# A change to a kernel

A Trainium2 kernel in Tile for eight cores. Each change is traced through the code before it is run; then its result is given, and at the end why.

## The inputs

From the reference program:

~~~python
kernel_name = 'mk_early_fusion_d1_tok_img1024_r4_550f61'
~~~

The reference program's inputs, by name, type and shape, before any split over the cores:

~~~text
x: bfloat16 [16, 3, 256, 256]
txt: bfloat16 [16, 128, 256]
L0_tok_scharr: bfloat16 [2, 1, 3, 3]
L0_attn_qkv_w: bfloat16 [768, 256]
L0_attn_qkv_b: bfloat16 [768]
L0_attn_proj_w: bfloat16 [256, 256]
L0_attn_proj_b: bfloat16 [256]
L0_ffn_gate_w: bfloat16 [8, 256]
L0_ffn_gate_b: bfloat16 [8]
L0_ffn_w1: bfloat16 [8, 256, 352]
L0_ffn_b1: bfloat16 [8, 352]
L0_ffn_w3: bfloat16 [8, 256, 352]
L0_ffn_b3: bfloat16 [8, 352]
L0_ffn_w2: bfloat16 [8, 352, 256]
L0_ffn_b2: bfloat16 [8, 256]
L0_ffn_sw1: bfloat16 [256, 352]
L0_ffn_sb1: bfloat16 [352]
L0_ffn_sw3: bfloat16 [256, 352]
L0_ffn_sb3: bfloat16 [352]
L0_ffn_sw2: bfloat16 [352, 256]
L0_ffn_sb2: bfloat16 [256]
~~~

## The kernel

This version passes the check below.

~~~python
import math
import numpy as np
import ml_dtypes
import concourse.bass as bass
from concourse import mybir
BF = mybir.dt.bfloat16
F32 = mybir.dt.float32
FR = mybir.dt.float32r
AF = mybir.ActivationFunctionType
OP = mybir.AluOpType
AX = mybir.AxisListType
SHARD = ("core_a", "core_b", "hbm")
E, D, H, HEADS = 8, 256, 352, 16
HT = [(0, 128), (128, 128), (256, 96)]
SLOPES = [(2.0 ** -0.5) ** k for k in range(1, 17)]
GRAY = (0.2989, 0.587, 0.114)
def input_shard_spec():
    return {"x": (SHARD, None, None, None), "txt": (SHARD, None, None)}
def _consts():
    bf = ml_dtypes.bfloat16
    p = np.arange(128)
    ident = np.eye(128, dtype=np.float32)
    eu = (p[None, :] == p[:, None] + 1).astype(np.float32)
    el = (p[None, :] == p[:, None] - 1).astype(np.float32)
    par = (p // 16) % 2
    sel = np.zeros((128, 8 * 128), np.float32)
    for e in range(8):
        sel[e, e * 128:(e + 1) * 128] = 1.0
    cb = np.concatenate([ident, eu, el, sel], axis=1).astype(bf)
    c = np.arange(192)
    rel = (p[:, None] - c[None, :]).astype(np.float32)
    ok = (rel <= 0) & (rel > -64)
    relm = np.where(ok, rel, -30000.0).astype(np.float32)
    masks = np.stack([1.0 - par, par], axis=1).astype(np.float32)
    cf = np.concatenate([relm, masks, ident], axis=1).astype(np.float32)
    return cb, cf
def kernel(tc, ins, outs):
    nc = tc.nc
    out = outs[0]
    cb_np, cf_np = _consts()
    cb_d = nc.inline_tensor(cb_np, name="cb")
    cf_d = nc.inline_tensor(cf_np, name="cf")
    with (
        tc.sbuf_pool(name="const", bufs=1) as cp,
        tc.sbuf_pool(name="work", bufs=2) as wp,
        tc.psum_pool(name="ps", bufs=6) as pp,
        tc.psum_pool(name="acc", bufs=1) as ap_,
    ):
        def ps(dtype=F32, cols=512):
            return pp.tile([128, cols], dtype, name="ps", tag="ps")
        epst = cp.tile([128, 1], F32, name="epst")
        nc.gpsimd.memset(epst[:], 1e-5)
        nc.scalar.preload_act_table_set("natural_log_exp_and_others")
        sc = cp.tile([128, 18], BF, name="sc")
        nc.scalar.dma_start(sc[:], ins["L0_tok_scharr"][:, :, :, :].rearrange("a b c d -> (a b c d)").partition_broadcast(128))
        cb = cp.tile([128, cb_np.shape[1]], BF, name="cbt")
        nc.sync.dma_start(cb[:], cb_d[:, :])
        xin = cp.tile([128, 2, 3, 512], BF, name="xin")
        for b in range(2):
            nc.sync.dma_start(xin[:, b], ins["x"][b].rearrange("c (p t) w -> p c (t w)", t=2))
        cf = cp.tile([128, cf_np.shape[1]], F32, name="cft")
        nc.scalar.dma_start(cf[:], cf_d[:, :])
        txt = cp.tile([128, 2, 256], BF, name="txt")
        nc.scalar.dma_start(txt[:], ins["txt"][:, :, :].rearrange("b p d -> p b d"))
        qkvw = cp.tile([128, 6, 256], BF, name="qkvw")
        nc.scalar.dma_start(qkvw[:], ins["L0_attn_qkv_w"][:, :].rearrange("(o p) d -> p o d", p=128))
        qkvb = cp.tile([6, 128], BF, name="qkvb")
        nc.scalar.dma_start(qkvb[:], ins["L0_attn_qkv_b"][:].rearrange("(o p) -> o p", p=128))
        bvb = cp.tile([128, 256], BF, name="bvb")
        nc.sync.dma_start(bvb[:], ins["L0_attn_qkv_b"][512:768].partition_broadcast(128))
        projw = cp.tile([128, 2, 256], BF, name="projw")
        nc.sync.dma_start(projw[:], ins["L0_attn_proj_w"][:, :].rearrange("(o p) d -> p o d", p=128))
        pbb = cp.tile([128, 256], BF, name="pbb")
        nc.sync.dma_start(pbb[:], ins["L0_attn_proj_b"][:].partition_broadcast(128))
        gatew = cp.tile([8, 256], BF, name="gatew")
        nc.sync.dma_start(gatew[:], ins["L0_ffn_gate_w"][:, :])
        gbb = cp.tile([128, 8], BF, name="gbb")
        nc.sync.dma_start(gbb[:], ins["L0_ffn_gate_b"][:].partition_broadcast(128))
        bias = cp.tile([18, 352], BF, name="bias")
        nc.sync.dma_start(bias[0:8], ins["L0_ffn_b1"][:, :])
        nc.sync.dma_start(bias[8:16], ins["L0_ffn_b3"][:, :])
        nc.sync.dma_start(bias[16:17], ins["L0_ffn_sb1"][:].unsqueeze(0))
        nc.sync.dma_start(bias[17:18], ins["L0_ffn_sb3"][:].unsqueeze(0))
        b2a = cp.tile([9, 256], BF, name="b2a")
        nc.sync.dma_start(b2a[0:8], ins["L0_ffn_b2"][:, :])
        nc.sync.dma_start(b2a[8:9], ins["L0_ffn_sb2"][:].unsqueeze(0))
        w1 = cp.tile([128, 9, 2, 352], BF, name="w1")
        w3 = cp.tile([128, 9, 2, 352], BF, name="w3")
        w2 = cp.tile([128, 9, 3, 256], BF, name="w2")
        nc.sync.dma_start(w1[:, 8], ins["L0_ffn_sw1"][:, :].rearrange("(c p) h -> p c h", p=128))
        nc.sync.dma_start(w3[:, 8], ins["L0_ffn_sw3"][:, :].rearrange("(c p) h -> p c h", p=128))
        nc.sync.dma_start(w2[:, 8, 0:2], ins["L0_ffn_sw2"][0:256, :].rearrange("(c p) d -> p c d", p=128))
        nc.sync.dma_start(w2[0:96, 8, 2], ins["L0_ffn_sw2"][256:352, :])
        for e0 in range(0, 8, 2):
            nc.sync.dma_start(w1[:, e0:e0 + 2], ins["L0_ffn_w1"][e0:e0 + 2].rearrange("e (c p) h -> p e c h", p=128))
            nc.sync.dma_start(w3[:, e0:e0 + 2], ins["L0_ffn_w3"][e0:e0 + 2].rearrange("e (c p) h -> p e c h", p=128))
            for e in (e0, e0 + 1):
                nc.sync.dma_start(w2[:, e, 0:2], ins["L0_ffn_w2"][e, 0:256].rearrange("(c p) d -> p c d", p=128))
            nc.sync.dma_start(w2[0:96, e0:e0 + 2, 2], ins["L0_ffn_w2"][e0:e0 + 2, 256:352].rearrange("e p d -> p e d"))
        ident, eu, el = cb[:, 0:128], cb[:, 128:256], cb[:, 256:384]
        sel = cb[0:8, 384:384 + 1024].rearrange("p (e m) -> p e m", e=8)
        relm, msk, identf = cf[:, 0:192], cf[:, 192:194], cf[:, 194:322]
        s3 = cp.tile([128, 2, 3, 3], BF, name="s3")
        nc.vector.tensor_scalar(s3[:].rearrange("p a b c -> p (a b c)"), sc[:], 0.5, None, OP.mult)
        mats = cp.tile([128, 3, 6, 128], FR, name="mats")
        tmpm = wp.tile([128, 2, 6, 128], F32, name="tmpm", tag="P", bufs=1)
        def bm(eng, dst, m, i):
            eng.tensor_tensor(
                dst.rearrange("p (a b) m -> p a b m", a=2),
                m.unsqueeze(1).unsqueeze(1).broadcast_to([128, 2, 3, 128]),
                s3[:, :, i, :].unsqueeze(3).broadcast_to([128, 2, 3, 128]),
                OP.mult)
        bm(nc.vector, mats[:, 0], ident, 1)
        bm(nc.vector, mats[:, 1], ident, 2)
        bm(nc.gpsimd, tmpm[:, 0], eu, 0)
        bm(nc.vector, mats[:, 2], ident, 0)
        bm(nc.gpsimd, tmpm[:, 1], el, 2)
        nc.vector.tensor_tensor(mats[:, 1], mats[:, 1], tmpm[:, 0], OP.add)
        nc.vector.tensor_tensor(mats[:, 2], mats[:, 2], tmpm[:, 1], OP.add)
        W = cp.tile([128, HEADS, 192], BF, name="W")
        for h in range(HEADS):
            nc.scalar.activation(W[:, h], relm, AF.Exp, scale=float(SLOPES[h]))
        wT = cp.tile([128, 2, 768], BF, name="wT")
        for c in range(2):
            t = ps(BF, 1024)
            for o in range(6):
                nc.tensor.transpose(t[:, o * 128:(o + 1) * 128], qkvw[:, o, c * 128:(c + 1) * 128], ident)
            nc.scalar.copy(wT[:, c], t[:, 0:768])
        pT = cp.tile([128, 2, 256], BF, name="pT")
        t = ps(BF, 1024)
        for c in range(2):
            for o in range(2):
                nc.tensor.transpose(t[:, c * 256 + o * 128:c * 256 + (o + 1) * 128], projw[:, o, c * 128:(c + 1) * 128], ident)
        nc.scalar.copy(pT[:].rearrange("p c o -> p (c o)"), t[:, 0:512])
        t = ps(BF, 1024)
        gT = cp.tile([128, 2, 8], FR, name="gT")
        qb = cp.tile([128, 6], F32, name="qb")
        bT = cp.tile([128, 3, 18], F32, name="bT")
        for c in range(2):
            nc.tensor.transpose(t[:, c * 8:(c + 1) * 8], gatew[:, c * 128:(c + 1) * 128], ident[0:8, 0:8])
        nc.tensor.transpose(t[:, 16:22], qkvb[:, :], ident[0:6, 0:6])
        for j, (o, n) in enumerate(HT):
            nc.tensor.transpose(t[0:n, 32 + 18 * j:50 + 18 * j], bias[:, o:o + n], ident[0:18, 0:18])
        nc.vector.tensor_copy(gT[:].rearrange("p c e -> p (c e)"), t[:, 0:16])
        nc.vector.tensor_copy(qb[:], t[:, 16:22])
        nc.vector.tensor_copy(bT[:, 0:2].rearrange("p c e -> p (c e)"), t[:, 32:68])
        nc.vector.tensor_copy(bT[0:96, 2], t[0:96, 68:86])
        gray = cp.tile([128, 2, 2, 258], FR, name="gray")
        nc.gpsimd.memset(gray[:, :, :, 0:1].bitcast(F32), 0.0)
        nc.gpsimd.memset(gray[:, :, :, 257:258].bitcast(F32), 0.0)
        hres = cp.tile([128, 2, 3, 256], F32, name="hres")
        for b in range(2):
            g0 = wp.tile([128, 512], F32, name="g0", bufs=1)
            nc.scalar.mul(g0[:], xin[:, b, 0], GRAY[0])
            g1 = wp.tile([128, 512], F32, name="g1", bufs=1)
            nc.vector.scalar_tensor_tensor(g1[:], xin[:, b, 1], GRAY[1], g0[:], OP.mult, OP.add)
            nc.vector.scalar_tensor_tensor(
                gray[:, b, :, 1:257], xin[:, b, 2].rearrange("p (t w) -> p t w", t=2), GRAY[2],
                g1[:].rearrange("p (t w) -> p t w", t=2), OP.mult, OP.add)
            for po in range(2):
                cv = ps()
                first = True
                for c in range(2):
                    for pi in range(2):
                        kind = 0 if pi == po else (1 if po == 0 else 2)
                        for dj in range(3):
                            nc.tensor.matmul(cv[:, c * 256:(c + 1) * 256], mats[:, kind, c * 3 + dj],
                                             gray[:, b, pi, dj:dj + 256], start=first,
                                             stop=(pi == 1 and dj == 2), skip_group_check=True)
                            first = False
                nc.vector.tensor_reduce(hres[:, b, po], cv[:].rearrange("p (c w) -> p w c", c=2), AX.X, OP.add,
                                        apply_absolute_value=True)
            nc.gpsimd.tensor_copy(hres[:, b, 2], txt[:, b])
        def layernorm(src, dst, tag):
            st = wp.tile([128, 3, 6], F32, name="st" + tag, tag="st")
            mv = wp.tile([128, 3, 2], F32, name="mv" + tag, tag="mv")
            for t_ in range(3):
                nc.vector.bn_stats(st[:, t_], src[:, t_])
                nc.vector.bn_aggr(mv[:, t_], st[:, t_])
            rs = wp.tile([128, 3], F32, name="rs" + tag, tag="rs")
            nc.scalar.activation(rs[:], mv[:, :, 1], AF.Ln, bias=epst[:, 0:1])
            nc.scalar.activation(rs[:], rs[:], AF.Exp, scale=-0.5)
            for t_ in range(3):
                nc.vector.tensor_scalar(dst[:, t_], src[:, t_], mv[:, t_, 0:1], rs[:, t_:t_ + 1], OP.subtract, OP.mult)
        h2 = cp.tile([128, 2, 3, 256], F32, name="h2")
        xn2T = cp.tile([128, 2, 2, 384], BF, name="xn2T")
        rwT = cp.tile([9, 2, 384], BF, name="rwT")
        nc.vector.memset(rwT[:], 1.0)
        rwb = cp.tile([128, 2, 8, 384], BF, name="rwb")
        last_exp = None
        for b in range(2):
            xn = wp.tile([128, 3, 256], BF, name="xn")
            layernorm(hres[:, b], xn, "a")
            hpb = wp.tile([128, 3, 256], F32, name="hpb", bufs=1)
            nc.gpsimd.tensor_tensor(hpb[:], hres[:, b], pbb[:].unsqueeze(1).broadcast_to([128, 3, 256]), OP.add)
            xnT = wp.tile([128, 2, 384], BF, name="xnT")
            for c in range(2):
                t = ps(BF, 1024)
                for k in range(3):
                    nc.tensor.transpose(t[:, k * 128:(k + 1) * 128], xn[:, k, c * 128:(c + 1) * 128], ident)
                nc.vector.tensor_copy(xnT[:, c, 0:256].rearrange("p (m o) -> p o m", o=2),
                                      t[:, 0:256].rearrange("p (o m) -> p o m", o=2))
                nc.scalar.copy(xnT[:, c, 256:384], t[:, 256:384])
            qT = wp.tile([128, 2, 384], BF, name="qT")
            kEO = wp.tile([128, 2, 2, 384], BF, name="kEO")
            va = wp.tile([128, 3, 16, 17], BF, name="va")
            for o in range(4):
                t = ps()
                for c in range(2):
                    nc.tensor.matmul(t[:, 0:384], wT[:, c, o * 128:(o + 1) * 128], xnT[:, c], start=(c == 0), stop=(c == 1))
                if o < 2:
                    nc.scalar.activation(qT[:, o], t[:, 0:384], AF.Identity, bias=qb[:, o:o + 1])
                else:
                    for e in range(2):
                        nc.vector.tensor_scalar(kEO[:, e, o - 2], t[:, 0:384], qb[:, o:o + 1], msk[:, e:e + 1], OP.add, OP.mult)
            nc.gpsimd.memset(va[:, :, :, 16:17], 1.0)
            for k in range(3):
                t = ps()
                for c in range(2):
                    nc.tensor.matmul(t[:, 0:256], xnT[:, c, k * 128:(k + 1) * 128], wT[:, c, 512:768], start=(c == 0), stop=(c == 1))
                nc.vector.tensor_tensor(va[:, k, :, 0:16], t[:, 0:256].rearrange("p (h d) -> p h d", h=16),
                                        bvb[:].rearrange("p (h d) -> p h d", h=16), OP.add)
            P = wp.tile([128, 16, 512], BF, name="P", bufs=1)
            KT = [(0, 0, 192), (128, 192, 192), (256, 384, 128)]
            for e in range(2):
                for ct in range(2):
                    ts = [ps() for g in range(4)]
                    for k0, col, n in KT:
                        for g in range(4):
                            r = slice(32 * g, 32 * g + 32)
                            nc.tensor.matmul(ts[g][:, col:col + n], kEO[r, e, ct, k0:k0 + 128], qT[r, ct, k0:k0 + n],
                                             start=(col == 0), stop=(col == 384), skip_group_check=True)
                    for g in range(4):
                        h = ct * 8 + 2 * g + e
                        ex = wp.tile([128, 512], BF, name="ex", bufs=3)
                        last_exp = nc.scalar.activation(ex[:], ts[g][:], AF.Exp, scale=0.25)
                        nc.vector.tensor_tensor(
                            P[:, h, 0:384].rearrange("p (a n) -> p a n", a=2), ex[:, 0:384].rearrange("p (a n) -> p a n", a=2),
                            W[:, h].unsqueeze(1).broadcast_to([128, 2, 192]), OP.mult)
                        nc.vector.tensor_tensor(P[:, h, 384:512], ex[:, 384:512], W[:, h, 0:128], OP.mult)
            O = wp.tile([128, 3, 256], BF, name="O")
            ov = [ps() for k in range(3)]
            for k in range(3):
                for h in range(16):
                    nc.tensor.matmul(ov[k][:, h * 17:h * 17 + 17], P[:, h, KT[k][1]:KT[k][1] + 128], va[:, k, h],
                                     start=(h == 0), stop=(k == 0), skip_group_check=True)
            for k in range(1, 3):
                for h in range(16):
                    c0 = KT[k - 1][1] + 128
                    nc.tensor.matmul(ov[k][0:64, h * 17:h * 17 + 17], P[:, h, c0:c0 + 64], va[:, k - 1, h],
                                     start=False, stop=True, skip_group_check=True)
            rc = wp.tile([128, 3, 16], F32, name="rc")
            for k in range(3):
                o3 = ov[k][:, 0:272].rearrange("p (h d) -> p h d", h=16)
                nc.vector.reciprocal(rc[:, k], o3[:, :, 16])
                nc.vector.tensor_tensor(O[:, k].rearrange("p (h d) -> p h d", h=16), o3[:, :, 0:16],
                                        rc[:, k].unsqueeze(2).broadcast_to([128, 16, 16]), OP.mult)
            OT = wp.tile([128, 2, 384], BF, name="OT")
            for c in range(2):
                t = ps(BF, 1024)
                for k in range(3):
                    nc.tensor.transpose(t[:, k * 128:(k + 1) * 128], O[:, k, c * 128:(c + 1) * 128], ident)
                nc.vector.tensor_copy(OT[:, c], t[:, 0:384])
            for k in range(3):
                t = ps()
                for c in range(2):
                    lt = OT[:, c, 256:384] if k == 2 else OT[:, c, 0:256].rearrange("p (m o) -> p o m", o=2)[:, k]
                    nc.tensor.matmul(t[:, 0:256], lt, pT[:, c], start=(c == 0), stop=(c == 1))
                nc.vector.tensor_tensor(h2[:, b, k], t[:, 0:256], hpb[:, k], OP.add)
            xn2 = wp.tile([128, 3, 256], F32, name="xn2", bufs=1)
            xn2R = wp.tile([128, 2, 384], FR, name="xn2R", bufs=1)
            layernorm(h2[:, b], xn2, "b")
            for c in range(2):
                t = ps()
                for k in range(3):
                    nc.tensor.transpose(t[:, k * 128:(k + 1) * 128], xn2[:, k, c * 128:(c + 1) * 128], identf)
                nc.vector.tensor_copy(xn2R[:, c], t[:, 0:384])
                nc.scalar.copy(xn2T[:, b, c], t[:, 0:384])
            t = ps()
            for k in range(3):
                for c in range(2):
                    nc.tensor.matmul(t[:, k * 8:k * 8 + 8], xn2R[:, c, k * 128:(k + 1) * 128], gT[:, c],
                                     start=(k == 0 and c == 0), stop=(c == 1), skip_group_check=True)
            lg = t[:, 0:24].rearrange("p (k e) -> p k e", k=3)
            mx = wp.tile([128, 3], F32, name="mx")
            nc.vector.tensor_reduce(mx[:], lg, AX.X, OP.max)
            sb = wp.tile([128, 3, 8], F32, name="sb")
            nc.vector.tensor_tensor(sb[:], lg, mx[:].unsqueeze(2).broadcast_to([128, 3, 8]), OP.subtract)
            nc.scalar.activation(sb[:], sb[:], AF.Exp)
            sm = wp.tile([128, 3], F32, name="sm")
            nc.vector.tensor_reduce(sm[:], sb[:], AX.X, OP.add)
            nc.vector.reciprocal(sm[:], sm[:])
            nc.vector.tensor_tensor(sb[:], sb[:], sm[:].unsqueeze(2).broadcast_to([128, 3, 8]), OP.mult)
            bi = wp.tile([128, 3, 8], F32, name="bi")
            nc.vector.tensor_tensor(bi[:], sb[:], gbb[:].unsqueeze(1).broadcast_to([128, 3, 8]), OP.add)
            m8 = wp.tile([128, 3, 8], F32, name="m8")
            for k in range(3):
                nc.vector.max(m8[:, k], bi[:, k])
            nc.vector.tensor_tensor(bi[:], bi[:], m8[:, :, 1:2].broadcast_to([128, 3, 8]), OP.is_ge)
            rw = wp.tile([128, 3, 8], BF, name="rw")
            nc.vector.tensor_tensor(rw[:], sb[:], bi[:], OP.mult)
            t = ps(BF, 1024)
            for k in range(3):
                nc.tensor.transpose(t[0:8, k * 128:(k + 1) * 128], rw[:, k], ident)
            nc.vector.tensor_copy(rwT[0:8, b], t[0:8, 0:384])
            for e in range(8):
                t = ps()
                nc.tensor.matmul(t[:, 0:384], sel[:, e], rwT[0:8, b], start=True, stop=True)
                nc.scalar.copy(rwb[:, b, e], t[:, 0:384])
        every = cp.tile([128, 8, 2, 768], BF, name="every")
        mine = cp.tile([128, 2, 768], BF, name="mine")
        first_silu = True
        for b in range(2):
            accA = ap_.tile([128, 512], F32, name="accA")
            accB = ap_.tile([128, 256], F32, name="accB")
            acc = [accA[:, 0:256], accA[:, 256:512], accB[:]]
            for k in range(3):
                nc.tensor.matmul(acc[k], rwT[:, b, k * 128:(k + 1) * 128], b2a[:], start=(k != 1), stop=False, skip_group_check=True)
            for e in [8] + list(range(8)):
                i1 = 16 if e == 8 else e
                i3 = 17 if e == 8 else 8 + e
                for j, (o, n) in enumerate(HT):
                    A1, A3 = ps(), ps()
                    for c in range(2):
                        nc.tensor.matmul(A3[0:n, 0:384], w3[:, e, c, o:o + n], xn2T[:, b, c], start=(c == 0), stop=(c == 1))
                    for c in range(2):
                        nc.tensor.matmul(A1[0:n, 0:384], w1[:, e, c, o:o + n], xn2T[:, b, c], start=(c == 0), stop=(c == 1))
                    u3 = wp.tile([128, 384], BF, name="u3", bufs=4)
                    nc.scalar.activation(u3[0:n], A3[0:n, 0:384], AF.Identity, bias=bT[0:n, j, i3:i3 + 1])
                    u = wp.tile([128, 384], BF, name="u", bufs=4)
                    nc.vector.scalar_tensor_tensor(u[0:n], A1[0:n, 0:384], bT[0:n, j, i1:i1 + 1], u3[0:n], OP.add, OP.mult)
                    s = wp.tile([128, 384], BF, name="s", bufs=4)
                    si = nc.scalar.activation(s[0:n], u[0:n], AF.Silu)
                    if first_silu:
                        first_silu = False
                        tc.add_manual_dep(si.ins, last_exp.ins.name, mybir.DependencyInfo(mybir.DependencyClass.NoSync, mybir.DependencyReason.DATA), reason="table order")
                    if e < 8:
                        hh = wp.tile([128, 384], BF, name="hh", bufs=4)
                        nc.vector.tensor_tensor(hh[0:n], s[0:n], rwb[0:n, b, e], OP.mult)
                    else:
                        hh = s
                    for k in range(3):
                        nc.tensor.matmul(acc[k], hh[0:n, k * 128:(k + 1) * 128], w2[0:n, e, j], start=False,
                                         stop=(e == 7 and j == 2), skip_group_check=True)
            for k in range(3):
                nc.vector.tensor_tensor(mine[:, b, k * 256:(k + 1) * 256], acc[k], h2[:, b, k], OP.add)
        ev = [every[:, :, b] for b in range(2)]
        with tc.collective(replica_groups=[list(range(8))], shared_outs=[every[:]], sems=2) as cc:
            incs = []
            for b in range(2):
                incs.append(cc.remote_dma_broadcast_einops(every[:, :, b], mine[:, b], remote_sem=cc.sems[b], repeat="R p f -> S p R f"))
            for b in range(2):
                cc.wait_inc(cc.sems[b], incs[b], acquire=[every[:, :, b]])
        for r in range(8):
            for b in range(2):
                q = nc.sync if (r + b) % 2 == 0 else nc.scalar
                q.dma_start(out[2 * r + b, 0:256].rearrange("(p t) d -> p (t d)", t=2), every[:, r, b, 0:512])
                q.dma_start(out[2 * r + b, 256:384], every[:, r, b, 512:768])
~~~

## The check

Each version is built for the chip and then run in the instruction-level simulator with its race detector on. The run must end, and the outputs must be finite and agree with the reference within bounds. A version can fail by a data race, a semaphore race, a deadlock, NaN or inf, wrong values, a read of memory that it has not written, or a refusal by the build. The simulator fills memory that was never written with NaN and refuses most reads of bytes that still belong to an earlier tile. Tile gives a tile its slot at its first write; tiles of one tag take their slots in the order in which the code first writes them, while other ready work may be reordered; a deadlock over slots is found when the kernel is built.

## Change 1, to the kernel above

~~~diff
--- before.py
+++ after.py
@@ -3,15 +3,23 @@
 import ml_dtypes
 import concourse.bass as bass
 from concourse import mybir
+from concourse.dve_ops import TENSOR_TENSOR_REDUCE
 BF = mybir.dt.bfloat16
 F32 = mybir.dt.float32
 FR = mybir.dt.float32r
+F16 = mybir.dt.float16
+I32 = mybir.dt.int32
+U16 = mybir.dt.uint16
+U32 = mybir.dt.uint32
 AF = mybir.ActivationFunctionType
 OP = mybir.AluOpType
 AX = mybir.AxisListType
 SHARD = ("core_a", "core_b", "hbm")
 E, D, H, HEADS = 8, 256, 352, 16
-HT = [(0, 128), (128, 128), (256, 96)]
+HT = [(0, 128), (128, 128), (224, 128)]
+CAP = 384
+PITCH = 392
+ROUND16 = 1.5 * 2.0 ** 27
 SLOPES = [(2.0 ** -0.5) ** k for k in range(1, 17)]
 GRAY = (0.2989, 0.587, 0.114)
 def input_shard_spec():
@@ -23,21 +31,26 @@
     eu = (p[None, :] == p[:, None] + 1).astype(np.float32)
     el = (p[None, :] == p[:, None] - 1).astype(np.float32)
     par = (p // 16) % 2
-    sel = np.zeros((128, 8 * 128), np.float32)
-    for e in range(8):
-        sel[e, e * 128:(e + 1) * 128] = 1.0
-    cb = np.concatenate([ident, eu, el, sel], axis=1).astype(bf)
+    before = (p[:, None] < p[None, :]).astype(np.float32)
+    cb = np.concatenate([ident, eu, el, before, np.ones((128, 128))], axis=1).astype(bf)
+    ch = np.concatenate([np.tile(p % 16, (128, 1)), np.tile(16 * np.arange(192), (128, 1))], axis=1).astype(np.float16)
     c = np.arange(192)
     rel = (p[:, None] - c[None, :]).astype(np.float32)
     ok = (rel <= 0) & (rel > -64)
     relm = np.where(ok, rel, -30000.0).astype(np.float32)
     masks = np.stack([1.0 - par, par], axis=1).astype(np.float32)
-    cf = np.concatenate([relm, masks, ident], axis=1).astype(np.float32)
-    return cb, cf
+    low = (p[:, None] % 16 == p[None, :] % 16).astype(np.float32)
+    high = 2.0 * (p[:, None] // 16 == np.arange(8)[None, :])
+    tok = 2.0 * (p[:, None] + 128 * np.arange(3)[None, :])
+    base = np.tile(CAP * np.arange(8), (128, 1))
+    iota8 = np.tile(np.arange(8), (128, 1))
+    cf = np.concatenate([relm, masks, ident, low, high, tok, base, iota8], axis=1).astype(np.float32)
+    return cb, cf, ch
 def kernel(tc, ins, outs):
     nc = tc.nc
     out = outs[0]
-    cb_np, cf_np = _consts()
+    cb_np, cf_np, ch_np = _consts()
+    ch_d = nc.inline_tensor(ch_np, name="ch")
     cb_d = nc.inline_tensor(cb_np, name="cb")
     cf_d = nc.inline_tensor(cf_np, name="cf")
     with (
@@ -60,6 +73,8 @@
             nc.sync.dma_start(xin[:, b], ins["x"][b].rearrange("c (p t) w -> p c (t w)", t=2))
         cf = cp.tile([128, cf_np.shape[1]], F32, name="cft")
         nc.scalar.dma_start(cf[:], cf_d[:, :])
+        ch = cp.tile([128, 320], F16, name="cht")
+        nc.scalar.dma_start(ch[:], ch_d[:, :])
         txt = cp.tile([128, 2, 256], BF, name="txt")
         nc.scalar.dma_start(txt[:], ins["txt"][:, :, :].rearrange("b p d -> p b d"))
         qkvw = cp.tile([128, 6, 256], BF, name="qkvw")
@@ -90,15 +105,19 @@
         nc.sync.dma_start(w1[:, 8], ins["L0_ffn_sw1"][:, :].rearrange("(c p) h -> p c h", p=128))
         nc.sync.dma_start(w3[:, 8], ins["L0_ffn_sw3"][:, :].rearrange("(c p) h -> p c h", p=128))
         nc.sync.dma_start(w2[:, 8, 0:2], ins["L0_ffn_sw2"][0:256, :].rearrange("(c p) d -> p c d", p=128))
-        nc.sync.dma_start(w2[0:96, 8, 2], ins["L0_ffn_sw2"][256:352, :])
+        nc.gpsimd.memset(w2[0:32, :, 2], 0.0)
+        nc.sync.dma_start(w2[32:128, 8, 2], ins["L0_ffn_sw2"][256:352, :])
         for e0 in range(0, 8, 2):
             nc.sync.dma_start(w1[:, e0:e0 + 2], ins["L0_ffn_w1"][e0:e0 + 2].rearrange("e (c p) h -> p e c h", p=128))
             nc.sync.dma_start(w3[:, e0:e0 + 2], ins["L0_ffn_w3"][e0:e0 + 2].rearrange("e (c p) h -> p e c h", p=128))
             for e in (e0, e0 + 1):
                 nc.sync.dma_start(w2[:, e, 0:2], ins["L0_ffn_w2"][e, 0:256].rearrange("(c p) d -> p c d", p=128))
-            nc.sync.dma_start(w2[0:96, e0:e0 + 2, 2], ins["L0_ffn_w2"][e0:e0 + 2, 256:352].rearrange("e p d -> p e d"))
+            nc.sync.dma_start(w2[32:128, e0:e0 + 2, 2], ins["L0_ffn_w2"][e0:e0 + 2, 256:352].rearrange("e p d -> p e d"))
         ident, eu, el = cb[:, 0:128], cb[:, 128:256], cb[:, 256:384]
-        sel = cb[0:8, 384:384 + 1024].rearrange("p (e m) -> p e m", e=8)
+        before, ones = cb[:, 384:512], cb[:, 512:640]
+        iota16, iotahi = ch[:, 0:128], ch[:, 128:320]
+        low, high, tok = cf[:, 322:450], cf[:, 450:458], cf[:, 458:461]
+        base8, iota8 = cf[:, 461:469], cf[:, 469:477]
         relm, msk, identf = cf[:, 0:192], cf[:, 192:194], cf[:, 194:322]
         s3 = cp.tile([128, 2, 3, 3], BF, name="s3")
         nc.vector.tensor_scalar(s3[:].rearrange("p a b c -> p (a b c)"), sc[:], 0.5, None, OP.mult)
@@ -143,8 +162,7 @@
             nc.tensor.transpose(t[0:n, 32 + 18 * j:50 + 18 * j], bias[:, o:o + n], ident[0:18, 0:18])
         nc.vector.tensor_copy(gT[:].rearrange("p c e -> p (c e)"), t[:, 0:16])
         nc.vector.tensor_copy(qb[:], t[:, 16:22])
-        nc.vector.tensor_copy(bT[:, 0:2].rearrange("p c e -> p (c e)"), t[:, 32:68])
-        nc.vector.tensor_copy(bT[0:96, 2], t[0:96, 68:86])
+        nc.vector.tensor_copy(bT[:].rearrange("p c e -> p (c e)"), t[:, 32:86])
         gray = cp.tile([128, 2, 2, 258], FR, name="gray")
         nc.gpsimd.memset(gray[:, :, :, 0:1].bitcast(F32), 0.0)
         nc.gpsimd.memset(gray[:, :, :, 257:258].bitcast(F32), 0.0)
@@ -183,11 +201,15 @@
             for t_ in range(3):
                 nc.vector.tensor_scalar(dst[:, t_], src[:, t_], mv[:, t_, 0:1], rs[:, t_:t_ + 1], OP.subtract, OP.mult)
         h2 = cp.tile([128, 2, 3, 256], F32, name="h2")
-        xn2T = cp.tile([128, 2, 2, 384], BF, name="xn2T")
+        xn2T = cp.tile([128, 2, 384, 2], BF, name="xn2T")
         rwT = cp.tile([9, 2, 384], BF, name="rwT")
         nc.vector.memset(rwT[:], 1.0)
-        rwb = cp.tile([128, 2, 8, 384], BF, name="rwb")
+        rwk = cp.tile([128, 2, 2, 3], F32, name="rwk")
+        idxA = cp.tile([128, 2, 192], U16, name="idxA")
+        idxB = cp.tile([128, 2, 48], U16, name="idxB")
+        cnt = cp.tile([1, 2, 8], I32, name="cnt")
         last_exp = None
+        P = wp.tile([128, 16, 512], BF, name="P", tag="P", bufs=1)
         for b in range(2):
             xn = wp.tile([128, 3, 256], BF, name="xn")
             layernorm(hres[:, b], xn, "a")
@@ -220,7 +242,6 @@
                     nc.tensor.matmul(t[:, 0:256], xnT[:, c, k * 128:(k + 1) * 128], wT[:, c, 512:768], start=(c == 0), stop=(c == 1))
                 nc.vector.tensor_tensor(va[:, k, :, 0:16], t[:, 0:256].rearrange("p (h d) -> p h d", h=16),
                                         bvb[:].rearrange("p (h d) -> p h d", h=16), OP.add)
-            P = wp.tile([128, 16, 512], BF, name="P", bufs=1)
             KT = [(0, 0, 192), (128, 192, 192), (256, 384, 128)]
             for e in range(2):
                 for ct in range(2):
@@ -275,7 +296,7 @@
                 for k in range(3):
                     nc.tensor.transpose(t[:, k * 128:(k + 1) * 128], xn2[:, k, c * 128:(c + 1) * 128], identf)
                 nc.vector.tensor_copy(xn2R[:, c], t[:, 0:384])
-                nc.scalar.copy(xn2T[:, b, c], t[:, 0:384])
+                nc.scalar.copy(xn2T[:, b, :, c], t[:, 0:384])
             t = ps()
             for k in range(3):
                 for c in range(2):
@@ -296,54 +317,138 @@
             m8 = wp.tile([128, 3, 8], F32, name="m8")
             for k in range(3):
                 nc.vector.max(m8[:, k], bi[:, k])
-            nc.vector.tensor_tensor(bi[:], bi[:], m8[:, :, 1:2].broadcast_to([128, 3, 8]), OP.is_ge)
+            mi = wp.tile([128, 3, 8], U32, name="mi")
+            for k in range(3):
+                nc.vector.max_index(mi[:, k], m8[:, k], bi[:, k])
+            mf = wp.tile([128, 3, 2], F32, name="mf")
+            nc.vector.tensor_copy(mf[:], mi[:, :, 0:2])
+            oh = wp.tile([128, 2, 3, 8], F32, name="oh")
+            nc.vector.tensor_tensor(oh[:], iota8.unsqueeze(1).unsqueeze(1).broadcast_to([128, 2, 3, 8]),
+                                    mf[:].rearrange("p t k -> p k t").unsqueeze(3).broadcast_to([128, 2, 3, 8]), OP.is_equal)
+            m = wp.tile([128, 3, 8], BF, name="m")
+            nc.vector.tensor_tensor(m[:], oh[:, 0], oh[:, 1], OP.add)
+            t = ps()
+            for k in range(3):
+                nc.tensor.matmul(t[:, k * 8:k * 8 + 8], before, m[:, k], start=(k == 0), stop=(k == 0), skip_group_check=True)
+                for kk in range(k):
+                    nc.tensor.matmul(t[:, k * 8:k * 8 + 8], ones, m[:, kk], start=False, stop=(kk == k - 1), skip_group_check=True)
+            for k in range(3):
+                nc.tensor.matmul(t[0:1, 24:32], ones[:, 0:1], m[:, k], start=False, stop=(k == 2), skip_group_check=True)
+            nc.vector.tensor_scalar(cnt[:, b], t[0:1, 24:32], 1.0, None, OP.max)
+            sl8 = wp.tile([128, 3, 8], F32, name="sl8")
+            nc.vector.tensor_tensor(sl8[:], t[:, 0:24].rearrange("p (k e) -> p k e", k=3), base8.unsqueeze(1).broadcast_to([128, 3, 8]), OP.add)
+            slw = wp.tile([128, 2, 3, 8], F32, name="slw")
+            nc.vector.tensor_tensor(slw[:], oh[:], sl8[:].unsqueeze(1).broadcast_to([128, 2, 3, 8]), OP.mult)
+            slot = wp.tile([128, 6], F32, name="slot")
+            nc.vector.tensor_reduce(slot[:], slw[:].rearrange("p k t e -> p (k t) e"), AX.X, OP.add)
+            lo = wp.tile([128, 6], F32, name="lo")
+            hi = wp.tile([128, 6], F32, name="hi")
+            nc.vector.tensor_scalar(hi[:], slot[:], -7.5, ROUND16, OP.add, OP.add)
+            nc.vector.tensor_scalar(hi[:], hi[:], -ROUND16, None, OP.add)
+            nc.vector.tensor_tensor(lo[:], slot[:], hi[:], OP.subtract)
+            L = wp.tile([128, 6, 128], F16, name="L", tag="g0", bufs=1)
+            R = wp.tile([128, 6, 192], F16, name="R", tag="xn2", bufs=1)
+            for q in range(6):
+                nc.vector.tensor_scalar(L[:, q], iota16, lo[:, q:q + 1], None, OP.is_equal)
+                nc.vector.tensor_scalar(R[:, q], iotahi, hi[:, q:q + 1], tok[:, q % 3:q % 3 + 1], OP.is_equal, OP.mult)
+            t = ps()
+            for q in range(6):
+                nc.tensor.matmul(t[:, 0:192], L[:, q], R[:, q], start=(q == 0), stop=(q == 5))
+            nc.vector.tensor_copy(idxA[:, b], t[:, 0:192])
+            dB = wp.tile([128, 6, 8], F32, name="dB")
+            nc.vector.tensor_tensor(dB[:], high.unsqueeze(1).broadcast_to([128, 6, 8]), slot[:].unsqueeze(2).broadcast_to([128, 6, 8]), OP.mult)
+            t = ps()
+            nc.tensor.matmul(t[:, 0:48], low, dB[:].rearrange("p q n -> p (q n)"), start=True, stop=True)
+            nc.scalar.copy(idxB[:, b], t[:, 0:48])
+            rwo = wp.tile([128, 2, 3, 8], F32, name="rwo")
+            nc.vector.tensor_tensor(rwo[:], oh[:], sb[:].unsqueeze(1).broadcast_to([128, 2, 3, 8]), OP.mult)
+            nc.vector.tensor_reduce(rwk[:, b].rearrange("p k t -> p (k t)"), rwo[:].rearrange("p k t e -> p (k t) e"), AX.X, OP.add)
             rw = wp.tile([128, 3, 8], BF, name="rw")
-            nc.vector.tensor_tensor(rw[:], sb[:], bi[:], OP.mult)
+            nc.vector.tensor_tensor(rw[:], rwo[:, 0], rwo[:, 1], OP.add)
             t = ps(BF, 1024)
             for k in range(3):
                 nc.tensor.transpose(t[0:8, k * 128:(k + 1) * 128], rw[:, k], ident)
             nc.vector.tensor_copy(rwT[0:8, b], t[0:8, 0:384])
-            for e in range(8):
-                t = ps()
-                nc.tensor.matmul(t[:, 0:384], sel[:, e], rwT[0:8, b], start=True, stop=True)
-                nc.scalar.copy(rwb[:, b, e], t[:, 0:384])
         every = cp.tile([128, 8, 2, 768], BF, name="every")
         mine = cp.tile([128, 2, 768], BF, name="mine")
         first_silu = True
+        regs = {}
+        for eng, nm in ((nc.tensor, "pe"), (nc.scalar, "act"), (nc.vector, "dve")):
+            regs[nm] = [eng.alloc_register("cnt_%s%d" % (nm, i)) for i in range(8)]
         for b in range(2):
+            shp = {}
+            for eng, nm, pats in ((nc.tensor, "pe", (1, 2)), (nc.scalar, "act", (1, 2, 3)), (nc.vector, "dve", (1, 2, 3))):
+                rg = regs[nm]
+                eng.reg_load(rg, cnt[0:1, b])
+                vals = [eng.snap(r, min_val=1, max_val=CAP) for r in rg]
+                for pi, pat in enumerate(pats):
+                    sh = [eng.shape_register(8 * pi + i) for i in range(8)]
+                    for i in (0, 4):
+                        eng.move_shape(sh[i:i + 4], [[(PITCH, 3), (1, v)] if pat == 3 else [(pat, v)] for v in vals[i:i + 4]])
+                    shp[nm, pat] = sh
             accA = ap_.tile([128, 512], F32, name="accA")
             accB = ap_.tile([128, 256], F32, name="accB")
             acc = [accA[:, 0:256], accA[:, 256:512], accB[:]]
             for k in range(3):
                 nc.tensor.matmul(acc[k], rwT[:, b, k * 128:(k + 1) * 128], b2a[:], start=(k != 1), stop=False, skip_group_check=True)
-            for e in [8] + list(range(8)):
-                i1 = 16 if e == 8 else e
-                i3 = 17 if e == 8 else 8 + e
+            for j, (o, n) in enumerate(HT):
+                A1, A3 = ps(), ps()
+                for A, w in ((A3, w3), (A1, w1)):
+                    for c in range(2):
+                        nc.tensor.matmul(A[:, 0:384], w[:, 8, c, o:o + n], xn2T[:, b, :, c], start=(c == 0), stop=(c == 1))
+                u3 = wp.tile([128, 384], BF, name="u3s", bufs=2)
+                nc.scalar.activation(u3[:], A3[:, 0:384], AF.Identity, bias=bT[:, j, 17:18])
+                u = wp.tile([128, 384], BF, name="us", bufs=2)
+                nc.vector.scalar_tensor_tensor(u[:], A1[:, 0:384], bT[:, j, 16:17], u3[:], OP.add, OP.mult)
+                s = wp.tile([128, 384], BF, name="ss", bufs=3)
+                si = nc.scalar.activation(s[:], u[:], AF.Silu)
+                if first_silu:
+                    first_silu = False
+                    tc.add_manual_dep(si.ins, last_exp.ins.name, mybir.DependencyInfo(mybir.DependencyClass.NoSync, mybir.DependencyReason.DATA), reason="table order")
+                for k in range(3):
+                    nc.tensor.matmul(acc[k], s[:, k * 128:(k + 1) * 128], w2[:, 8, j], start=False, stop=(j == 2), skip_group_check=True)
+            for k in range(3):
+                nc.vector.tensor_tensor(h2[:, b, k], acc[k], h2[:, b, k], OP.add)
+            oeT = P[:].rearrange("p h n -> p (h n)")[:, 0:8 * CAP * 2].rearrange("p (e n c) -> p e n c", e=8, c=2)
+            for e in range(8):
+                xg = wp.tile([128, CAP, 2], BF, name="xg", bufs=4)
+                nc.gpsimd.indirect_copy(xg[:], xn2T[:, b], idxA[:, b, e * 24:(e + 1) * 24], True)
+                pe1, pe2 = shp["pe", 1][e], shp["pe", 2][e]
+                ac1, ac2, ac3 = shp["act", 1][e], shp["act", 2][e], shp["act", 3][e]
+                dv1, dv2, dv3 = shp["dve", 1][e], shp["dve", 2][e], shp["dve", 3][e]
+                u1 = wp.tile([128, 3, PITCH], BF, name="u1", bufs=2)
+                u3 = wp.tile([128, 3, PITCH], BF, name="u3", bufs=2)
                 for j, (o, n) in enumerate(HT):
                     A1, A3 = ps(), ps()
+                    for A, w in ((A3, w3), (A1, w1)):
+                        for c in range(2):
+                            nc.tensor.matmul(A[:, 0:CAP].shape_from_register(pe1), w[:, e, c, o:o + n],
+                                             xg[:, :, c].shape_from_register(pe2), start=(c == 0), stop=(c == 1))
+                    nc.scalar.activation(u3[:, j, 0:CAP].shape_from_register(ac1), A3[:, 0:CAP].shape_from_register(ac1), AF.Identity,
+                                         bias=bT[:, j, 8 + e:9 + e])
+                    nc.vector.tensor_scalar(u1[:, j, 0:CAP].shape_from_register(dv1), A1[:, 0:CAP].shape_from_register(dv1), bT[:, j, e:e + 1], None, OP.add)
+                nc.vector.custom_op(TENSOR_TENSOR_REDUCE, out=u3[:, :, 0:CAP].shape_from_register(dv3), in0=u1[:, :, 0:CAP].shape_from_register(dv3),
+                                    in1=u3[:, :, 0:CAP].shape_from_register(dv3), s1=1.0)
+                nc.scalar.activation(u1[:, :, 0:CAP].shape_from_register(ac3), u3[:, :, 0:CAP].shape_from_register(ac3), AF.Silu)
+                for c in range(2):
+                    Dn = ps()
+                    for j in range(3):
+                        nc.tensor.matmul(Dn[:, 0:CAP].shape_from_register(pe1), w2[:, e, j, c * 128:(c + 1) * 128],
+                                         u1[:, j, 0:CAP].shape_from_register(pe1), start=(j == 0), stop=(j == 2))
+                    if c == 0:
+                        nc.scalar.activation(oeT[:, e, :, c].shape_from_register(ac2), Dn[:, 0:CAP].shape_from_register(ac1), AF.Copy)
+                    else:
+                        nc.vector.tensor_copy(oeT[:, e, :, c].shape_from_register(dv2), Dn[:, 0:CAP].shape_from_register(dv1))
+            for q in range(2):
+                cg = wp.tile([128, 384, 2], BF, name="cg", tag="xn")
+                nc.gpsimd.indirect_copy(cg[:], oeT.rearrange("p e n c -> p (e n) c"), idxB[:, b, q * 24:(q + 1) * 24], True)
+                t = ps(BF, 1024)
+                for k in range(3):
                     for c in range(2):
-                        nc.tensor.matmul(A3[0:n, 0:384], w3[:, e, c, o:o + n], xn2T[:, b, c], start=(c == 0), stop=(c == 1))
-                    for c in range(2):
-                        nc.tensor.matmul(A1[0:n, 0:384], w1[:, e, c, o:o + n], xn2T[:, b, c], start=(c == 0), stop=(c == 1))
-                    u3 = wp.tile([128, 384], BF, name="u3", bufs=4)
-                    nc.scalar.activation(u3[0:n], A3[0:n, 0:384], AF.Identity, bias=bT[0:n, j, i3:i3 + 1])
-                    u = wp.tile([128, 384], BF, name="u", bufs=4)
-                    nc.vector.scalar_tensor_tensor(u[0:n], A1[0:n, 0:384], bT[0:n, j, i1:i1 + 1], u3[0:n], OP.add, OP.mult)
-                    s = wp.tile([128, 384], BF, name="s", bufs=4)
-                    si = nc.scalar.activation(s[0:n], u[0:n], AF.Silu)
-                    if first_silu:
-                        first_silu = False
-                        tc.add_manual_dep(si.ins, last_exp.ins.name, mybir.DependencyInfo(mybir.DependencyClass.NoSync, mybir.DependencyReason.DATA), reason="table order")
-                    if e < 8:
-                        hh = wp.tile([128, 384], BF, name="hh", bufs=4)
-                        nc.vector.tensor_tensor(hh[0:n], s[0:n], rwb[0:n, b, e], OP.mult)
-                    else:
-                        hh = s
-                    for k in range(3):
-                        nc.tensor.matmul(acc[k], hh[0:n, k * 128:(k + 1) * 128], w2[0:n, e, j], start=False,
-                                         stop=(e == 7 and j == 2), skip_group_check=True)
-            for k in range(3):
-                nc.vector.tensor_tensor(mine[:, b, k * 256:(k + 1) * 256], acc[k], h2[:, b, k], OP.add)
+                        nc.tensor.transpose(t[:, k * 256 + c * 128:k * 256 + (c + 1) * 128], cg[:, k * 128:(k + 1) * 128, c], ident)
+                for k in range(3):
+                    dst = h2[:, b, k] if q == 0 else mine[:, b, k * 256:(k + 1) * 256]
+                    nc.vector.scalar_tensor_tensor(dst, t[:, k * 256:(k + 1) * 256], rwk[:, b, q, k:k + 1], h2[:, b, k], OP.mult, OP.add)
         ev = [every[:, :, b] for b in range(2)]
         with tc.collective(replica_groups=[list(range(8))], shared_outs=[every[:]], sems=2) as cc:
             incs = []
~~~

### Trace

Step 1. Hunks in order.
- Imports add a custom Vector op and dtypes. `HT` becomes three 128-row pieces, the last at 224. `CAP=384`, `PITCH=392`.
- `_consts`: `sel` is replaced by `before`, `ones`, `ch` and extra `cf` columns.
- `ch` tile and its load.
- `w2`: rows 0:32 of chunk 2 are memset, and the loads move to rows 32:128.
- New slices of `cb`, `ch`, `cf`.
- `bT` is copied by one instruction.
- `xn2T` has c innermost. `rwb` goes; `rwk`, `idxA`, `idxB`, `cnt` come. `P` is made once, before the b loop.
- Router: top-2 indices, one-hots, counts, slots, index tables, weights. `L` takes tag `g0`, `R` takes tag `xn2`.
- FFN: registers and shape registers, shared expert apart, gathered experts with run-time lengths, `oeT` inside `P`, gathers back, `cg` in tag `xn`.

Step 2. Constant columns. `cb` is 5*128 = 640 wide; `before` is 384:512 and `ones` 512:640. `cf` runs 192, 194, 322, then low to 450, high to 458, tok to 461, base to 469, iota8 to 477. The slices match. `ch` is 128+192 = 320, as its tile is.

Step 3. Does the overlapping third piece count hidden rows 224..255 twice? Its partition p is hidden row 224+p. `w2[32:128, ..., 2]` holds rows 256..351, so p=32 meets 256. Partitions 0..31 meet `nc.gpsimd.memset(w2[0:32, :, 2], 0.0)`, so their contribution is zero; their activations are real finite values from `w1[..., 224:352]`. Memset and loads are disjoint. Bias transposes fill columns 32:50, 50:68, 68:86 on all 128 partitions, so the single copy of 54 columns reads written PSUM.

Step 4. Counts in one bank. k=0 has `start=True`, clearing bits of the bank in all four quadrants. k=1 at columns 8:16 has start False and clear bits: it overwrites, then `ones` adds. k=2 overwrites, then adds twice. Columns 24:32 on partition 0 are clear in quadrant 0: the first overwrites, two add. The Trainium skill's PSUM page describes exactly this with one first-matmul flag per bank. `before[p,m]=p<m` used as stationary gives the number of earlier tokens, an exclusive rank. `cnt` is at least 1 and at most 384.

Step 5. Slot split. ROUND16 = 1.5*2^27, where the fp32 spacing is 16. Slot 0: -7.5 rounds to 0. Slot 15: 7.5 rounds to 0. Slot 16: 8.5 rounds to 16. Slot 3071: 3063.5 rounds to 3056, lo 15. The Vector engine computes in fp32, so `hi` and `lo` are exact. In fp16, 3056 is a multiple of 16 and exact; tok is at most 766, exact.

Step 6. `idxA`. q = choice*3 + tile, since `slw` is [2,3,8] flattened; `tok[:, q % 3]` is then the right tile. The product gives, at partition p and column c, 2*token for slot 16c + p%16. Columns e*24..e*24+23 cover slots 384e..384e+383. Empty slots sum to 0, hence token 0: a valid read. All 192 columns are written.

Step 7. `idxB`. `high` selects group n with factor 2, `low` sums over equal p%16, so column q*8+n at partition p holds 2*slot of token 16n+p%16. Choice q takes 24 columns, tile-major: token order. The maximum is 6142 and fits uint16. Both tables use element offsets doubled for the pair of c. The Trainium skill does not say what unit the gather uses; the doubling is the same for source widths [384,2] and [3072,2], so no inconsistency shows.

Step 8. Tag reuse. Order on `g0`: g0 b=0, g0 b=1, L b=0, L b=1. On `xn2`: xn2, R, xn2, R; each R follows the transposes that read xn2, and the next xn2 waits for matmuls already issued. On `xn`: xn, xn, then four cg. No later owner is needed by an earlier one. Sizes: L 1536 of 2048 bytes, R 2304 of 3072, cg 1536 equal.

Step 9. `P` reused as `oeT`. Can a gather read NaN? `oeT` uses 8*384*2 = 6144 of 8192 elements. Attention writes P 0:384 and 384:512 of every head, so bytes beyond each count hold old finite probabilities, and no slot index names them. FFN b=0 writes after the b=1 attention reads of the same tile, an ordering that follows from one tile's access history. `tmpm` shares tag P and is read before P's first write.

Step 10. Run-time lengths. Take v=90. Matmul writes A columns 0:90; Scalar and Vector read 90; `u1` and `u3` get 90 in each row of pitch 392. Pattern 3 is [(392,3),(1,90)], matching [128,3,392]. `Dn` writes 90, and `oeT` receives step 2. `xg[:, :, c]` uses pattern (2,v). No read outruns its write. For v=384 the rows still end below 392.

Step 11. Are shape registers of b=0 overwritten by b=1 too early? For both b, `eng.reg_load(rg, cnt[0:1, b])` hits the same eight count registers and `move_shape` the same shape registers 0..15 or 0..23 on each engine. `cnt[:, 1]` is ready before the FFN starts, so data readiness alone would not hold them back. Each engine's stream is in order, so the question is only whether the scheduler moves them ahead of b=0's users. The lines that track registers are not printed; this remains a risk rather than a finding.

Step 12. The custom op: `out=u3`, `in0=u1`, `in1=u3`, `s1=1.0`, no accumulator argument. Output equals input in1 element for element, so reading precedes writing at each position. Its arithmetic lies in an unseen import; the intended u1*u3 then Silu matches the old `(A1+b1)*u3`. Both inputs start at partition 0, so the different-quadrant hang does not apply.

Step 13. PSUM and engine rules. Six `ps` banks plus accA and accB make 8. GpSimd touches only `xn2T`, `oeT`, index tables, `xg`, `cg`: all SBUF. The final bf16 transposes fill 768 columns with unit steps, even counts.

Step 14. Combination. `acc` holds rwT·b2a (experts' b2 plus sb2 through the ones row) plus the shared expert; it is added into h2. q=0 adds rwk·t to h2, q=1 writes mine from the updated h2. `rwk[:, b, q, k]` follows [2,3] order. Each term occurs once. accA's single slot passes to b=1 after the h2 adds.

Step 15. Space. `rwb` frees 12288 bytes and u, u3, s, hh free another 12288. New: xg 6144, u1 and u3 4704 each, u3s and us 1536 each, ss 2304, about 20.9 KB, plus small tiles and `ch`. Net change is about zero.

Step 16. Weighing. No certain fault was met. The riskiest new access is the gather from `oeT` over bytes only partly rewritten, closed by attention's full writes of `P` and by slot ranks below `cnt`. Left open are the unit of the gather's indices, register reuse across b and the unseen custom op. The forecast is a pass.

Verdict before the run: it passes the check (chance of passing: 66 in 100).

### Result

The version passed the check.

## Why change 1 passed

A near version read memory that it had not written, or went out of bounds:

~~~text
concourse.bass_interp.WorkerFailure: Worker process crashed during simulation: 1 (exit code 1), 2 (exit code 1), 3 (exit code 1), 4 (exit code 1), 5 (exit code 1), 6 (exit code 1), 7 (exit code 1), 8 (exit code 1)
Worker 1 raised RuntimeError: Attempt to read data for sbuf tensor oeT_1351 (id: 164) accessed memory that's potentially conflicting with
- P_807 (line 244, id: 109)
(The other workers' errors are in this exception's `raised`, and on stderr.)
~~~

From that version to this one:

~~~diff
--- before.py
+++ after.py
@@ -41,6 +41,6 @@
     masks = np.stack([1.0 - par, par], axis=1).astype(np.float32)
     low = (p[:, None] % 16 == p[None, :] % 16).astype(np.float32)
-    high = (p[:, None] // 16 == np.arange(8)[None, :]).astype(np.float32)
-    tok = p[:, None] + 128 * np.arange(3)[None, :]
+    high = 2.0 * (p[:, None] // 16 == np.arange(8)[None, :])
+    tok = 2.0 * (p[:, None] + 128 * np.arange(3)[None, :])
     base = np.tile(CAP * np.arange(8), (128, 1))
     iota8 = np.tile(np.arange(8), (128, 1))
@@ -210,4 +210,5 @@
         cnt = cp.tile([1, 2, 8], I32, name="cnt")
         last_exp = None
+        P = wp.tile([128, 16, 512], BF, name="P", tag="P", bufs=1)
         for b in range(2):
             xn = wp.tile([128, 3, 256], BF, name="xn")
@@ -242,5 +243,4 @@
                 nc.vector.tensor_tensor(va[:, k, :, 0:16], t[:, 0:256].rearrange("p (h d) -> p h d", h=16),
                                         bvb[:].rearrange("p (h d) -> p h d", h=16), OP.add)
-            P = wp.tile([128, 16, 512], BF, name="P", bufs=1)
             KT = [(0, 0, 192), (128, 192, 192), (256, 384, 128)]
             for e in range(2):
@@ -410,5 +410,5 @@
             for k in range(3):
                 nc.vector.tensor_tensor(h2[:, b, k], acc[k], h2[:, b, k], OP.add)
-            oeT = wp.tile([128, 8, CAP, 2], BF, name="oeT", tag="P", bufs=1)
+            oeT = P[:].rearrange("p h n -> p (h n)")[:, 0:8 * CAP * 2].rearrange("p (e n c) -> p e n c", e=8, c=2)
             for e in range(8):
                 xg = wp.tile([128, CAP, 2], BF, name="xg", bufs=4)
@@ -442,5 +442,5 @@
             for q in range(2):
                 cg = wp.tile([128, 384, 2], BF, name="cg", tag="xn")
-                nc.gpsimd.indirect_copy(cg[:], oeT[:].rearrange("p e n c -> p (e n) c"), idxB[:, b, q * 24:(q + 1) * 24], True)
+                nc.gpsimd.indirect_copy(cg[:], oeT.rearrange("p e n c -> p (e n) c"), idxB[:, b, q * 24:(q + 1) * 24], True)
                 t = ps(BF, 1024)
                 for k in range(3):
~~~

The place most likely to break is the gather back. `indirect_copy` takes all of `oeT`, 8*384*2 = 6144 elements per partition, but each expert writes only as many pairs as its run-time count.

Here `oeT` is a view, `P[:].rearrange("p h n -> p (h n)")[:, 0:8 * CAP * 2]`, of the single `P` made before the b loop. Attention writes columns 0:384 and 384:512 for all 16 heads, so all 8192 elements are written under that tile before any expert runs. Unreached slots therefore hold finite values of the same tile, and `idxB` names only slots that a token received.

The near version made `oeT = wp.tile([128, 8, CAP, 2], BF, name="oeT", tag="P", bufs=1)`, a new tile in `P`'s slot. Its message names a read of `oeT_1351` conflicting with `P_807`: bytes that `oeT` had not rewritten still belonged to `P`. That rule comes from the check and the message. The message names no instruction, but the back-gather is the only line that reads `oeT`.

The near version also left `high` and `tok` undoubled. Whether its gathers touched unfilled slots for that reason is not shown by its message, and that edit alone was not run.

On a chip. No chip run of this version is shown, and a pass in the simulator leaves that open.

The trace in hindsight. The forecast was right. Step 9 decided it: it asked whether the back-gather could meet unwritten bytes and closed that with attention's full write of the same tile. One clause there is false for b=1: "bytes beyond each count hold old finite probabilities". Some of those bytes can hold expert outputs that the b=0 FFN stored in the same view; they are also finite and unnamed by `idxB`. Step 13's list of what GpSimd touches is also too short: the change itself adds `nc.gpsimd.memset(w2[0:32, :, 2], 0.0)`, and GpSimd still writes `epst`, `tmpm`, `gray`, `hres`, `hpb` and `va`; all of these are in SBUF, so its conclusion stands. Step 7 left the index unit open, step 11 the tracking of shape registers and step 12 the imported op; all three rested on unprinted lines. The pass settles them for the simulator only.

To carry over. When run-time lengths leave a buffer partly written and a later gather takes the whole of it, check whether the buffer is a new tile in a reused slot or a view of a tile already written in full.
